# A change to a kernel

A Trainium2 kernel in Tile for eight cores. Each change is traced through the code before it is run; then its result is given, and at the end why.

## The inputs

From the reference program:

~~~python
kernel_name = 'mk_metaformer_d1_conv_nhwc768_r2_ca2980'
~~~

The reference program's inputs, by name, type and shape, before any split over the cores:

~~~text
x: bfloat16 [1, 48, 48, 384]
L0_conv_qkv_w: bfloat16 [384, 1152]
L0_conv_qkv_b: bfloat16 [1152]
L0_conv_proj_w: bfloat16 [384, 384]
L0_conv_proj_b: bfloat16 [384]
L0_conv_rel_pos_h: bfloat16 [95, 32]
L0_conv_rel_pos_w: bfloat16 [95, 32]
L0_ffn_Wg: bfloat16 [384, 8]
L0_ffn_bg: bfloat16 [8]
L0_ffn_W1: bfloat16 [8, 384, 1536]
L0_ffn_b1: bfloat16 [8, 1536]
L0_ffn_W2: bfloat16 [8, 1536, 384]
L0_ffn_b2: bfloat16 [8, 384]
~~~

## The kernel

This version passes the check below. Parts that the changes do not touch are left out, as marked.

~~~python
from contextlib import ExitStack
import concourse.bass as bass
from concourse import mybir
from concourse.kernels.custom_comms.mesh import (
    tile_mesh_allgather_device,
    tile_mesh_alltoall_device,
)
BF = mybir.dt.bfloat16
F32 = mybir.dt.float32
F16 = mybir.dt.float16
I32 = mybir.dt.int32
U32 = mybir.dt.uint32
ACTF = mybir.ActivationFunctionType
# ... lines 14 to 17 left out
SHIFT = 40.0
NT = 288
NSLOT = 576
HEADS = [2, 0, 1]
# ... lines 22 to 24 left out
def kernel(tc, ins, outs):
# ... lines 26 to 36 left out
    PE, ACT, DVE, POOL = (mybir.EngineType.PE, mybir.EngineType.Activation, mybir.EngineType.DVE,
                          mybir.EngineType.Pool)
    es = ExitStack()
    with es:
        const = es.enter_context(tc.sbuf_pool(name="const", bufs=1))
        early = es.enter_context(tc.sbuf_pool(name="early", bufs=1))
        wts = es.enter_context(tc.sbuf_pool(name="wts", bufs=1))
        es_c = ExitStack()
        attc = es_c.enter_context(tc.sbuf_pool(name="attc", bufs=1))
        stat = es_c.enter_context(tc.sbuf_pool(name="stat", bufs=3))
        ppool = es_c.enter_context(tc.sbuf_pool(name="ppool", bufs=3))
# ... lines 48 to 58 left out
        qb = pre.tile([96, 1], BF, name="qb")
# ... lines 60 to 78 left out
        wp = early.tile([96, 4, 384], BF, name="wp")
        nc.sync.dma_start(out=wp[:], in_=proj_w.rearrange("(g d) f -> d g f", d=96))
        bv = early.tile([96, 4], BF, name="bv")
        with nc.allow_non_contiguous_dma(reason="tiny"):
            nc.sync.dma_start(out=bv[:], in_=qkv_b[768:1152].rearrange("(g d) -> d g", d=96))
        pbT = early.tile([128, 3], BF, name="pbT")
        with nc.allow_non_contiguous_dma(reason="tiny"):
            nc.sync.dma_start(out=pbT[:], in_=proj_b.rearrange("(n p) -> p n", p=128))
        pb = early.tile([1, 384], BF, name="pb")
# ... lines 88 to 90 left out
        bgt = early.tile([96, 8], BF, name="bgt")
        nc.sync.dma_start(out=bgt[:], in_=bg[:].partition_broadcast(96))
        b1in = early.tile([96, 128], BF, name="b1in")
        nc.sync.dma_start(out=b1in[:], in_=b1.rearrange("e (n p) -> (e n) p", p=128))
        b2in = early.tile([24, 128], BF, name="b2in")
        nc.sync.dma_start(out=b2in[:], in_=b2.rearrange("e (n p) -> (e n) p", p=128))
        xloc = early.tile([96, 3, 384], BF, name="xloc")
        xv = x.rearrange("(hf t q s j) c -> q hf s j t c", hf=2, t=3, q=3, s=8, j=16)
        for qq in range(3):
            for h2 in range(2):
                p0 = qq * 32 + h2 * 16
                nc.sync.dma_start(out=xloc[p0:p0 + 16, :, :],
# ... lines 103 to 115 left out
        identh = const.tile([128, 128], F16, name="identh")
        nhalf = const.tile([128, 9], F32, name="nhalf")
        jrev = pre.tile([95, 95], BF, name="jrev")
        zer = attc.tile([128, 297], BF, name="zer")
        junk = pre.tile([128, 512], BF, name="junk")
        relT = pre.tile([96, 24, 96], BF, name="relT")
        relW = pre.tile([96, 48, 96], BF, name="relW")
        kaug = attc.tile([128, 3, 2304], F16, name="kaug")
        qaug = attc.tile([128, 3, 1152], F16, name="qaug")
        vaug = attc.tile([128, 18, 3, 33], F16, name="vaug")
        attn = attc.tile([128, 9, 96], F16, name="attn")
        half1 = attc.tile([128, 3, 9, 33], F32, name="half1")
        okt = attc.tile([128, 3, 9], F32, name="okt")
        xT = pre.tile([128, 3, 2304], F16, name="xT")
        qst = pre.tile([96, 1152], F16, name="qst")
        kst = pre.tile([96, 2304], F16, name="kst")
        ones = early.tile([128, 128], BF, name="ones")
        upper = early.tile([96, 96], BF, name="upper")
        iota576 = early.tile([96, NSLOT], F16, name="iota576")
# ... lines 135 to 141 stand in the diff
        wpg = early.tile([96, 4, 2, 8], F16, name="wpg")
        xg = early.tile([96, 3, 8], F32, name="xg")
        recv = early.tile([128, 9, 96], F16, name="recv")
        def windows(a, n, w):
            return bass.AP(a.tensor, a.offset, [a.ap[0], [1, n], [1, w]])
        lnst = {}
        def ln_stats(c):
            mv = stat.tile([128, 3, 2], F32, name="mv")
            st = stat.tile([128, 3, 6], F32, name="st")
            for k in range(3):
                nc.vector.bn_stats(out=st[:, k, :], in_=xt[c][:, k, :])
            for k in range(3):
                nc.vector.bn_aggr(out=mv[:, k, :], in_=st[:, k, :])
            rs = stat.tile([128, 3], F32, name="rs")
            nc.vector.tensor_scalar(rs[:], mv[:, :, 1], 1e-6, None, op0=ALU.add)
            nc.gpsimd.tensor_tensor(out=rs[:], in0=rs[:], in1=nhalf[:, 0:3], op=ALU.pow)
            lnst[c] = (mv, rs)
        def ln_norm(c):
            mv, rs = lnst[c]
            xn = pre.tile([128, 3, 384], F16, name="xn", bufs=3)
            for k in range(3):
                nc.vector.tensor_scalar(xn[:, k, :], xt[c][:, k, :], mv[:, k, 0:1], rs[:, k:k + 1],
                                  op0=ALU.subtract, op1=ALU.mult)
            lnst[c] = xn
# ... lines 166 to 173 left out
        def k_evac(ps, c):
            cs = slice(c * 384, (c + 1) * 384)
            if c == 0:
                nc.vector.tensor_scalar(kaug[96:128, 2, cs], ps[64:96, :], SCALE, None, op0=ALU.mult)
            nc.vector.tensor_scalar(kst[:, cs], ps[0:96, :], SCALE, None, op0=ALU.mult)
            for hh in HEADS[1 if c == 0 else 0:]:
                nc.gpsimd.tensor_copy(kaug[96:128, hh, cs], kst[32 * hh:32 * hh + 32, cs])
        def v_evac(ps, c):
            nc.vector.tensor_copy(vaug[:, 3 * c:3 * c + 3, :, 0:32], ps.rearrange("p k (h d) -> p k h d", h=3))
        qv = qaug[:, :, :].rearrange("p h (i w) -> p w h i", w=48)
        qs = qst[:, :].rearrange("p (i w) -> p w i", w=48)
        def relh_mms(pss, col, i0, n):
            for i in range(i0, i0 + n):
                for hh in pss:
                    r = slice(32 * hh, 32 * hh + 32)
                    nc.tensor.matmul(pss[hh][0:96, col + (i - i0) * 48:col + (i - i0 + 1) * 48], relT[r, 23 - i, :],
                                     qst[r, 48 * i:48 * i + 48], start=True, stop=True)
        def relw_mms(pss, col, w0, n):
            for w in range(w0, w0 + n):
                for hh in pss:
                    r = slice(32 * hh, 32 * hh + 32)
                    nc.tensor.matmul(pss[hh][0:96, col + (w - w0) * 24:col + (w - w0 + 1) * 24], relW[r, 47 - w, :],
                                     qs[r, w, :], start=True, stop=True)
        def relw_evac(ps, hh, w0, n):
            nc.vector.tensor_tensor(out=qv[0:96, w0:w0 + n, hh, :], in0=ps[:, 0:24 * n].rearrange("p (w i) -> p w i", i=24),
                                    in1=qv[0:96, w0:w0 + n, hh, :], op=ALU.add)
        with tc.manual_schedule(engines={PE, ACT, DVE, POOL}):
            nc.gpsimd.memset(identf[:], 1.0)
            nc.gpsimd.affine_select(out=identf[:], in_=identf[:], pattern=[[-1, 128]], compare_op=ALU.is_equal,
                                    fill=0.0, base=0, channel_multiplier=1)
            nc.gpsimd.memset(jrev[:], 1.0)
            nc.gpsimd.affine_select(out=jrev[:], in_=jrev[:], pattern=[[1, 95]], compare_op=ALU.is_equal,
                                    fill=0.0, base=-94, channel_multiplier=1)
            nc.gpsimd.memset(nhalf[:], -0.5)
            nc.gpsimd.memset(relT[:, :, 48:96], 0.0)
            nc.gpsimd.memset(relW[:, :, 0:48], 0.0)
            nc.gpsimd.memset(vaug[:, :, :, 32:33], 1.0)
# ... lines 211 to 213 left out
            nc.vector.tensor_copy(identh[:], identf[:])
            nc.vector.tensor_tensor(
                out=kaug[0:96, 2, :].rearrange("p (a b) -> p a b", a=48),
                in0=ident[0:96, 0:48].unsqueeze(2).broadcast_to([96, 48, 48]),
                in1=ident[0:96, 48:96].unsqueeze(1).broadcast_to([96, 48, 48]), op=ALU.add)
            turn = [0]
            def bank(dt=F32, at=None):
                if at is None:
# ... lines 222 to 228 stand in the diff
                if at is not None:
                    spare = bank(at=at)
                    for _ in range(n):
                        nc.tensor.matmul(spare[:], junk[:, 0:128], junk[:], start=True, stop=True)
                    return
                for _ in range(n):
                    nc.tensor.matmul(warm[:], junk[:, 0:128], junk[:], start=True, stop=True)
            keep_warm(5)
            pr = bank(BF)
            nc.tensor.transpose(pr[0:96, 0:95], relw_in[:].rearrange("p a b -> p (a b)"), jrev[:])
            nc.tensor.transpose(pr[0:96, 96:143], relA_in[:].rearrange("p a b -> p (a b)"), jrev[0:47, 48:95])
            nc.scalar.copy(relW[:, :, 48:96], windows(pr[0:96, 0:1], 48, 48))
            nc.scalar.copy(relT[:, :, 0:24], windows(pr[0:96, 96:97], 24, 24))
            keep_warm(6)
            pr2 = bank(BF)
            nc.tensor.transpose(pr2[0:96, 0:47], relB_in[:].rearrange("p a b -> p (a b)"), jrev[0:47, 48:95])
            nc.scalar.copy(relT[:, :, 24:48], windows(pr2[0:96, 0:1], 24, 24))
            keep_warm(13)
            def st_tr(c):
                xn = lnst[c]
                for cb in range(3):
                    ps = bank(F16)
                    for k in range(3):
                        nc.tensor.transpose(ps[:, k * 128:(k + 1) * 128], xn[:, k, cb * 128:(cb + 1) * 128], identh[:])
                    (nc.scalar.copy if c < 2 else nc.vector.tensor_copy)(xT[:, cb, c * 384:(c + 1) * 384], ps[:, 0:384])
            def q_mm(c):
                cs = slice(c * 384, (c + 1) * 384)
                ps = bank()
# ... lines 257 to 264 stand in the diff
                k_mms(pk[0:96, 0:384], c)
                k_evac(pk[:, 0:384], c)
# ... lines 267 to 273 stand in the diff
            ln_stats(2)
            st_tr(0)
            ln_norm(1)
            keep_warm(2)
            q_mm(0)
            ln_norm(2)
# ... lines 280 to 313 stand in the diff
            w01 = {0: bank(at=2), 1: bank(at=3)}
# ... lines 315 to 337 stand in the diff
            nc.gpsimd.affine_select(out=upper[:], in_=ones[0:96, 0:96], pattern=[[1, 96]], compare_op=ALU.is_gt, fill=0.0,
                                    base=0, channel_multiplier=-1)
            nc.gpsimd.iota(iota576[:], [[1, NSLOT]], base=0, channel_multiplier=0, allow_small_or_imprecise_dtypes=True)
            nc.gpsimd.iota(iota8[:], [[1, 8]], base=0, channel_multiplier=0, allow_small_or_imprecise_dtypes=True)
            es_p.close()
            spool = es_q.enter_context(tc.psum_pool(name="spool", bufs=3, reuse_waits="tile"))
            misc = es_q.enter_context(tc.psum_pool(name="misc", bufs=1, reuse_waits="tile"))
            todo = []
            def t_tr(c, cb):
                xn = lnst[c]
                ps = misc.tile([128, 3, 128], F16, name="mtr", tag="m")
                for k in range(3):
                    nc.tensor.transpose(ps[:, k, :], xn[:, k, cb * 128:(cb + 1) * 128], identh[:])
                nc.vector.tensor_copy(xT[:, cb, c * 384:(c + 1) * 384], ps[:].rearrange("p a b -> p (a b)"))
            def t_k(c):
                ps = misc.tile([128, 384], F32, name="mk", tag="m")
                k_mms(ps[0:96, :], c)
                k_evac(ps[:], c)
            def t_v(c):
                ps = misc.tile([128, 3, 96], F32, name="mvv", tag="m")
# ... lines 358 to 360 left out
            for c in range(3, 6):
                for cb in range(3):
                    todo.append(lambda c=c, cb=cb: t_tr(c, cb))
                todo.append(lambda c=c: t_k(c))
                todo.append(lambda c=c: t_v(c))
            todo[4] = lambda: (t_tr(3, 2), ln_norm(4))
            todo[6] = lambda: (t_v(3), ln_stats(5))
            todo[9] = lambda: (t_tr(4, 2), ln_norm(5))
            def p_b():
                ps = misc.tile([128, 128], BF, name="mb", tag="m")
# ... lines 371 to 374 left out
            wgf = attc.tile([128, 3, 8], F32, name="wgf")
            cmean = attc.tile([128, 128], F32, name="cmean")
            def p_wg():
                nc.gpsimd.memset(cmean[:], 1.0 / 384.0)
                nc.vector.tensor_copy(wgf[:], wgt[:])
            def p_wg2():
                ps = misc.tile([128, 8], F32, name="mg", tag="m")
                for n in range(3):
                    nc.tensor.matmul(ps[:], cmean[:], wgf[:, n, :], start=n == 0, stop=n == 2)
                nc.vector.tensor_tensor(out=wgc[:], in0=wgf[:], in1=ps[:].unsqueeze(1).broadcast_to([128, 3, 8]), op=ALU.subtract)
                nc.vector.tensor_copy(wgh[:, 0, :, :], wgc[:])
                nc.vector.tensor_tensor(out=wgh[:, 1, :, :], in0=wgc[:], in1=wgh[:, 0, :, :], op=ALU.subtract)
            wpTs, xrTs = {}, {}
            def p_wpg(gg):
                wpT = attc.tile([128, 3, 96], BF, name="wpT")
                ps = misc.tile([128, 3, 96], BF, name="mwt", tag="m")
                for n in range(3):
                    nc.tensor.transpose(ps[:, n, :], wp[:, gg, n * 128:(n + 1) * 128], ident[0:96, 0:96])
                nc.vector.tensor_copy(wpT[:], ps[:])
                wpTs[gg] = wpT
            def p_wpg2(gg):
                wpT = wpTs[gg]
                ps = misc.tile([96, 2, 8], F32, name="mwg", tag="m")
                for n in range(3):
                    nc.tensor.matmul(ps[:], wpT[:, n, :], wgh[:, :, n, :], start=n == 0, stop=n == 2)
                nc.vector.tensor_copy(wpgf[:, gg, :], ps[:, 0, :])
                nc.vector.tensor_tensor(out=wpgf[:, gg, :], in0=wpgf[:, gg, :], in1=ps[:, 1, :], op=ALU.add)
                nc.vector.tensor_copy(wpg[:, gg, 0, :], wpgf[:, gg, :])
# ... lines 403 to 409 stand in the diff
                nc.vector.tensor_copy(xrT[:], ps[:])
# ... lines 411 to 421 stand in the diff
            def s_tile(ti):
                us = tiles[ti]
                sp = spool.tile([128, 1024], F32, name="sp")
                sps[ti] = sp
                i = 0
                while i < len(us):
                    hh, kb, q = us[i]
                    j = i
                    while j < len(us) and us[j][:2] == (hh, kb) and j // 4 == i // 4:
                        j += 1
# ... lines 432 to 439 stand in the diff
                        accs[hh] = misc.tile([128, 9, 33], F32, name="acc", bufs=1)
                        nc.tensor.matmul(accs[hh][:].rearrange("p a b -> p (a b)"), ident[:], zer[:], start=True, stop=False,
                                         skip_group_check=True)
                    nc.tensor.matmul(accs[hh][:, q, :], pts[ti][:, i * 128:(i + 1) * 128], vaug[:, kb, hh, :], start=False,
                                     stop=kb % 9 == 8 and q == 8, skip_group_check=True)
                    if kb == 8 and q == 8:
                        nc.vector.tensor_copy(half1[:, hh, :, :], accs[hh][:])
                    if kb == 17 and q == 8:
                        full = stat.tile([128, 9, 33], F32, name="full", bufs=1)
                        nc.vector.tensor_tensor(out=full[:], in0=accs[hh][:], in1=half1[:, hh, :, :], op=ALU.add)
                        rl = stat.tile([128, 9], F32, name="rl")
                        nc.vector.reciprocal(rl[:], full[:, :, 32])
# ... lines 452 to 461 stand in the diff
                if ti + 2 < len(tiles):
# ... lines 463 to 468 stand in the diff
                        if not todo:
                            es_r.close()
# ... lines 471 to 477 stand in the diff
            okf = attc.tile([128, 27], BF, name="okf")
# ... lines 479 to 486 stand in the diff
            nc.vector.tensor_scalar(bad[:], tot[:], 128.0 * 27.0, None, op0=ALU.not_equal)
        es_q.close()
        flag = nc.values_load(bad[0:1, 0:1], engines=[PE, ACT, DVE, POOL, mybir.EngineType.SP], min_val=0, max_val=1,
                              skip_runtime_bounds_check_because="the flag is 0 or 1")
        with tc.If(flag, preferred_fallthrough_block=False):
            with tc.psum_pool(name="fs", bufs=1) as fs, tc.psum_pool(name="ft", bufs=1) as ft, \
                    tc.sbuf_pool(name="fb", bufs=1) as fb:
                qfl = qaug[:].rearrange("p h t -> p (h t)")
                kfl = kaug[:].rearrange("p h t -> p (h t)")
                vfl = vaug[:].rearrange("p k h d -> p k (h d)")
                afl = attn[:].rearrange("p q f -> p (q f)")
                with tc.For_i(0, 3) as hh:
                    with tc.For_i(0, 9) as q:
# ... lines 500 to 506 left out
                        nc.vector.tensor_scalar(nm[:, 0:1], nm[:, 0:1], -1.0, None, op0=ALU.mult)
                        prow = fb.tile([128, 2304], F16, name="prow")
                        nc.scalar.activation(out=prow[:], in_=srow[:], func=ACTF.Exp, bias=nm[:, 0:1])
                        pv = ft.tile([128, 33], F32, name="pv")
                        for kb in range(18):
                            ptp = ft.tile([128, 128], F16, name="ptp")
                            nc.tensor.transpose(ptp[:], prow[:, kb * 128:(kb + 1) * 128], identh[:])
                            pts = fb.tile([128, 128], F16, name="pts", bufs=2)
                            nc.vector.tensor_copy(pts[:], ptp[:])
                            nc.tensor.matmul(pv[:], pts[:], vfl[:, kb, bass.ds(hh * 33, 33)], start=kb == 0, stop=kb == 17)
                        nc.vector.reciprocal(nm[:, 1:2], pv[:, 32:33])
                        nc.vector.tensor_scalar(afl[:, bass.ds(q * 96 + hh * 32, 32)], pv[:, 0:32], nm[:, 1:2], None,
                                                op0=ALU.mult)
# ... lines 520 to 522 left out
        mo = es.enter_context(tc.sbuf_pool(name="mo", bufs=1))
        x2 = mo.tile([96, 3, 384], F32, name="x2")
        xs = mo.tile([128, 3, NSLOT + NT], BF, name="xs")
        y = mo.tile([128, 3, NSLOT + NT], F16, name="y")
        gt = mo.tile([128, 5, 288], F16, name="gt")
        yes = [mo.tile([128, 3, NT], F16, name=f"ye{k}") for k in range(2)]
        mv2 = mo.tile([96, 3, 2], F32, name="mv2")
        rs2 = mo.tile([96, 3], F32, name="rs2")
        lg = mo.tile([96, 3, 8], F32, name="lg")
        mx = mo.tile([96, 3, 8], F32, name="mx")
        mi = mo.tile([96, 3, 8], U32, name="mi")
        mif = mo.tile([96, 3, 2], F32, name="mif")
        cnt = mo.tile([1, 16], I32, name="cnt")
        pos = mo.tile([96, 3, 2], F32, name="pos")
        gv = mo.tile([96, 3, 2], F32, name="gv")
        ex = mo.tile([96, 3, 8], F32, name="ex")
        sm = mo.tile([96, 3], F32, name="sm")
        es_t = ExitStack()
        rt = es_t.enter_context(tc.sbuf_pool(name="rt", bufs=1))
        aT = rt.tile([96, 4, 288], F16, name="aT")
# ... lines 543 to 568 stand in the diff
                    nc.tensor.transpose(pa[:, k, :], recv[:, 3 * T + k, :], identh[:])
                dst = aT[:, :, 96 * T:96 * T + 96].rearrange("p g (q j) -> p q g j", q=3)
                src = pa[:].rearrange("p q (g j) -> p q g j", g=4)
                if T == 1:
                    nc.scalar.copy(dst, src)
                else:
                    nc.vector.tensor_copy(dst, src)
# ... lines 576 to 601 stand in the diff
            gtm = rt.tile([96, 3, 2, 8], BF, name="gtm")
            sel = rt.tile([96, 3, 16], BF, name="sel")
            io = iota8[:].unsqueeze(1).unsqueeze(1).broadcast_to([96, 3, 2, 8])
            ix = mif[:].unsqueeze(3).broadcast_to([96, 3, 2, 8])
            nc.vector.tensor_tensor(out=oh[:], in0=io, in1=ix, op=ALU.is_equal)
            nc.vector.tensor_tensor(out=gtm[:], in0=io, in1=ix, op=ALU.is_gt)
            nc.vector.tensor_tensor(out=sel[:, :, 0:8], in0=oh[:, :, 0, :], in1=oh[:, :, 1, :], op=ALU.add)
            nc.vector.tensor_tensor(out=sel[:, :, 8:16], in0=gtm[:, :, 0, :], in1=gtm[:, :, 1, :], op=ALU.add)
            ppos = pp.tile([96, 3, 8], F32, name="ppos", tag="d", bufs=1)
            for T in range(3):
                ops = [(upper[:], sel[:, T, 0:8])] + [(ones[0:96, 0:96], sel[:, t, 0:8]) for t in range(T)] + \
                      [(ones[0:96, 0:96], sel[:, t, 8:16]) for t in range(3)]
                for i, (l, r) in enumerate(ops):
                    nc.tensor.matmul(ppos[:, T, :], l, r, start=i == 0, stop=i == len(ops) - 1)
# ... lines 616 to 664 stand in the diff
                off = nc.values_load(cnt[0:1, 8 + p:9 + p], engines=[DVE], min_val=0, max_val=NSLOT,
                                     skip_runtime_bounds_check_because=skip)
                if p == 0:
                    xes[p] = xs
                else:
                    xes[p] = hpool.tile([128, 3, NT], BF, name="xe")
                    nc.vector.tensor_copy(xes[p][:], xs[:, :, bass.ds(off, NT)])
# ... lines 672 to 677 left out
                hts[p] = hpool.tile([128, 12, NT], BF, name="ht")
            def f1(p, fb):
# ... lines 680 to 682 left out
                for cb in range(3):
                    nc.tensor.matmul(ps[:].shape_from_register(sr[0]), w1t[e][:, cb, fb * 128:(fb + 1) * 128],
                                     xes[p][:, cb, 0:NT].shape_from_register(sr[0]), start=cb == 0, stop=cb == 2)
                nc.scalar.activation(out=hts[p][:, fb, :].shape_from_register(sr[1]), in_=ps[:].shape_from_register(sr[1]),
                                     func=ACTF.Gelu, bias=b1T[:, e * 12 + fb:e * 12 + fb + 1])
            def f2(p, fb, yps):
                off, sr = regs[p]
                e = p
                for cb in range(3):
                    nc.tensor.matmul(yps[cb][:].shape_from_register(sr[0]), w2t[e][:, fb, cb * 128:(cb + 1) * 128],
                                     hts[p][:, fb, :].shape_from_register(sr[0]), start=fb == 0, stop=fb == 11)
            def f2_out(p, yps):
                off, sr = regs[p]
                e = p
                for cb in range(3):
                    nc.vector.tensor_scalar(yes[p % 2][:, cb, :].shape_from_register(sr[2]), yps[cb][:].shape_from_register(sr[2]),
                                            b2T[:, e * 3 + cb:e * 3 + cb + 1], None, op0=ALU.add)
                nc.vector.tensor_copy(y[:, :, bass.ds(off, NT)], yes[p % 2][:])
            with tc.manual_schedule(engines={PE, ACT, DVE}):
                prep(0)
                prep(1)
                for fb in range(12):
# ... lines 705 to 714 stand in the diff
        es_h.close()
        fin = es.enter_context(tc.sbuf_pool(name="fin", bufs=1))
        ys = fin.tile([128, 5, 384], F16, name="ys")
        mine = fin.tile([96, 3, 384], BF, name="mine")
        ov = out.rearrange("(h t q s j) c -> t q h j s c", h=2, t=3, q=3, s=8, j=16)
        with tc.psum_pool(name="cp", bufs=2) as cp:
            for sb in range(5):
                w = min(128, NSLOT - sb * 128)
                pys = cp.tile([128, 3, 128], F16, name="pys", bufs=5)
                for cb in range(3):
                    nc.tensor.transpose(pys[0:w, cb, :], y[:, cb, sb * 128:sb * 128 + w], identh[:])
                if sb % 2:
                    nc.vector.tensor_copy(ys[0:w, sb, :], pys[0:w, :, :].rearrange("p a b -> p (a b)"))
                else:
                    nc.scalar.copy(ys[0:w, sb, :], pys[0:w, :, :].rearrange("p a b -> p (a b)"))
            for T in range(3):
                po = cp.tile([96, 384], F32, name="po", bufs=3)
                for sb in range(5):
                    w = min(128, NSLOT - sb * 128)
                    nc.tensor.matmul(po[:], gt[0:w, sb, T * 96:(T + 1) * 96], ys[0:w, sb, :], start=sb == 0, stop=sb == 4)
                nc.vector.tensor_tensor(out=mine[:, T, :], in0=po[:], in1=x2[:, T, :], op=ALU.add)
                ev = fin.tile([96, 8, 384], BF, name="ev", bufs=3)
# ... lines 737 to 741 left out
~~~

## The check

Each version is built for the chip and then run in the instruction-level simulator with its race detector on. The run must end, and the outputs must be finite and agree with the reference within bounds. A version can fail by a data race, a semaphore race, a deadlock, NaN or inf, wrong values, a read of memory that it has not written, or a refusal by the build. The simulator fills memory that was never written with NaN and refuses most reads of bytes that still belong to an earlier tile. Tile gives a tile its slot at its first write; tiles of one tag take their slots in the order in which the code first writes them, while other ready work may be reordered; a deadlock over slots is found when the kernel is built.

## Change 1, to the kernel above

~~~diff
--- before.py
+++ after.py
@@ -135,7 +135,6 @@
         iota8 = early.tile([96, 8], F32, name="iota8")
         b1T = early.tile([128, 96], F32, name="b1T")
         b2T = early.tile([128, 24], F32, name="b2T")
-        xres = early.tile([96, 3, 384], F32, name="xres")
         wgc = early.tile([128, 3, 8], F32, name="wgc")
         wgh = early.tile([128, 2, 3, 8], BF, name="wgh")
         wpgf = early.tile([96, 4, 8], F32, name="wpgf")
@@ -222,7 +221,7 @@
                     at = turn[0] % 7
                     turn[0] += 1
                 return prep.tile([128, 512 if dt == F32 else 1024], dt, name="bk", tag=f"bk{at}")
-            for k in range(7):
+            for k in (4, 5, 0, 1, 2, 3, 6):
                 bank(at=k)
             warm = bank(at=7)
             def keep_warm(n, at=None):
@@ -257,8 +256,7 @@
                 for n in range(3):
                     nc.tensor.matmul(ps[0:96, 0:384], wqkv[:, n, 0, :], xT[:, n, cs], start=n == 0, stop=n == 2)
                 nc.scalar.activation(out=qst[:, cs], in_=ps[0:96, 0:384], func=ACTF.Identity, bias=qb[:, :])
-                nc.scalar.activation(out=qaug[96:128, 2, cs], in_=ps[64:96, 0:384], func=ACTF.Identity, bias=qb[64:96, :])
-                for hh in range(2):
+                for hh in HEADS:
                     nc.gpsimd.tensor_copy(qaug[96:128, hh, cs], qst[32 * hh:32 * hh + 32, cs])
             def k_mm(c, at=None):
                 pk = bank(at=at)
@@ -267,7 +265,7 @@
             def st_v(c, at=None):
                 ps = bank(at=at)
                 v_mms(ps[:, 0:288].rearrange("p (k f) -> p k f", k=3), c)
-                nc.scalar.copy(vaug[:, 3 * c:3 * c + 3, :, 0:32], ps[:, 0:288].rearrange("p (k h d) -> p k h d", k=3, h=3))
+                nc.vector.tensor_copy(vaug[:, 3 * c:3 * c + 3, :, 0:32], ps[:, 0:288].rearrange("p (k h d) -> p k h d", k=3, h=3))
             ln_stats(0)
             ln_stats(1)
             ln_norm(0)
@@ -280,34 +278,35 @@
             keep_warm(2)
             st_tr(1)
             keep_warm(2)
+            st_tr(2)
             q_mm(1)
+            q_mm(2)
             k_mm(0)
-            keep_warm(2)
-            st_tr(2)
-            keep_warm(2)
-            q_mm(2)
             st_v(0)
-            ln_stats(3)
+            k_mm(1)
+            st_v(1)
             def rel_h(ps, hh, i0, n):
                 nc.scalar.copy(qaug[0:96, hh, 48 * i0:48 * (i0 + n)], ps[0:96, 0:48 * n])
             ln_stats(4)
-            k_mm(1, 7)
-            st_v(1, 6)
             ra = {2: bank(at=0), 0: bank(at=2), 1: bank(at=3)}
+            rb = {2: bank(at=1), 0: bank(at=4), 1: bank(at=5)}
+            c6, c7 = bank(at=6), bank(at=7)
             relh_mms(ra, 0, 0, 10)
-            rb = {2: bank(at=1), 0: bank(at=4), 1: bank(at=5)}
             relh_mms(rb, 0, 10, 10)
-            c20 = {2: bank(at=6), 0: bank(at=7)}
-            relh_mms(c20, 0, 20, 4)
-            relw_mms(c20, 192, 42, 6)
+            relh_mms({2: c6, 0: c7}, 0, 20, 4)
+            for k in range(6):
+                if k < 4:
+                    relh_mms({1: c7}, 192 + 48 * k, 20 + k, 1)
+                relw_mms({2: c6}, 192 + 24 * k, 42 + k, 1)
             rel_h(ra[2], 2, 0, 10)
             rel_h(rb[2], 2, 10, 10)
-            rel_h(c20[2], 2, 20, 4)
+            rel_h(c6, 2, 20, 4)
             for hh in range(2):
-                rel_h(ra[hh], hh, 0, 10)
+                nc.vector.tensor_copy(qaug[0:96, hh, 0:480], ra[hh][0:96, 0:480])
             for hh in range(2):
                 rel_h(rb[hh], hh, 10, 10)
-            rel_h(c20[0], 0, 20, 4)
+            for hh in range(2):
+                nc.scalar.copy(qaug[0:96, hh, 960:1152], c7[0:96, 192 * hh:192 * hh + 192])
             wa = {2: bank(at=0)}
             relw_mms(wa, 0, 0, 21)
             wb = {2: bank(at=1)}
@@ -315,23 +314,38 @@
             for k in range(21):
                 relw_mms(wb, 24 * k, 21 + k, 1)
                 relw_mms(w01, 24 * k, k, 1)
-            relw_evac(c20[2][0:96, 192:], 2, 42, 6)
+            relw_evac(c6[0:96, 192:], 2, 42, 6)
             relw_evac(wa[2][0:96, :], 2, 0, 21)
             relw_evac(wb[2][0:96, :], 2, 21, 21)
-            c1 = {1: bank(at=6)}
-            w23 = {0: bank(at=4), 1: bank(at=5)}
-            relh_mms(c1, 0, 20, 4)
-            for k in range(21):
-                relw_mms(w23, 24 * k, 21 + k, 1)
-            relw_mms(c1, 192, 42, 6)
-            rel_h(c1[1], 1, 20, 4)
             relw_evac(w01[0][0:96, :], 0, 0, 21)
             relw_evac(w01[1][0:96, :], 1, 0, 21)
-            relw_evac(c20[0][0:96, 192:], 0, 42, 6)
-            relw_evac(c1[1][0:96, 192:], 1, 42, 6)
+            first = {0: [bank(at=0), bank(at=1)]}
+            for k in range(2):
+                nc.tensor.matmul(first[0][k][:], kaug[:, 2, 0:128], qaug[:, 2, 512 * k:512 * k + 512], start=True, stop=True)
+            w23 = {0: bank(at=4), 1: bank(at=5)}
+            c6 = bank(at=6)
+            for k in range(6):
+                relw_mms({0: c6}, 24 * k, 42 + k, 1)
+                relw_mms({1: w23[1]}, 24 * k, 21 + k, 1)
+            for k in range(6):
+                relw_mms({1: c6}, 144 + 24 * k, 42 + k, 1)
+                relw_mms({0: w23[0]}, 24 * k, 21 + k, 1)
+            for k in range(6, 21):
+                relw_mms(w23, 24 * k, 21 + k, 1)
+            first[1] = [bank(at=2), bank(at=3)]
+            nc.tensor.matmul(first[1][0][:, 0:128], kaug[:, 2, 0:128], qaug[:, 2, 1024:1152], start=True, stop=True)
+            nc.tensor.matmul(first[1][0][:, 128:512], kaug[:, 2, 128:256], qaug[:, 2, 0:384], start=True, stop=True)
+            nc.tensor.matmul(first[1][1][:], kaug[:, 2, 128:256], qaug[:, 2, 384:896], start=True, stop=True)
             for hh in range(2):
                 relw_evac(w23[hh][0:96, :], hh, 21, 21)
-            ln_norm(3)
+            for hh in range(2):
+                relw_evac(c6[0:96, 144 * hh:], hh, 42, 6)
+            ln_stats(3)
+            pts = {}
+            for ti in range(2):
+                pts[ti] = ppool.tile([128, 1024], BF, name="pt")
+                for k in range(2):
+                    nc.scalar.activation(out=pts[ti][:, 512 * k:512 * k + 512], in_=first[ti][k][:], func=ACTF.Exp, bias=-SHIFT)
             for hh in range(2):
                 nc.gpsimd.tensor_copy(kaug[0:96, hh, :], kaug[0:96, 2, :])
             nc.gpsimd.memset(ones[:], 1.0)
@@ -403,7 +417,7 @@
                 nc.vector.tensor_tensor(out=wpg[:, gg, 1, :], in0=wpgf[:, gg, :], in1=wpg[:, gg, 0, :], op=ALU.subtract)
             bvh = early.tile([96, 4], F16, name="bvh")
             def p_xT(T):
-                xrT = early.tile([128, 3, 96], BF, name=f"xrT{T}")
+                xrT = attc.tile([128, 3, 96], BF, name="xrT")
                 ps = misc.tile([128, 3, 96], BF, name="mxt", tag="m")
                 for n in range(3):
                     nc.tensor.transpose(ps[:, n, :], xloc[:, T, n * 128:(n + 1) * 128], ident[0:96, 0:96])
@@ -411,11 +425,30 @@
                 xrTs[T] = xrT
                 if T == 0:
                     nc.vector.tensor_copy(bvh[:], bv[:])
-            posts = [p_b, p_wg, p_wg2]
+            rrow = early.tile([1, 2, 384], BF, name="rrow")
+            def p_row():
+                ps = misc.tile([1, 384], F32, name="mrow", tag="m")
+                for gg in range(4):
+                    nc.tensor.matmul(ps[:], bv[:, gg:gg + 1], wp[:, gg, :], start=gg == 0, stop=False)
+                nc.tensor.matmul(ps[:], ones[0:1, 0:1], pb[:], start=False, stop=True)
+                nc.vector.tensor_copy(rrow[:, 0, :], ps[:])
+                nc.vector.tensor_tensor(out=rrow[:, 1, :], in0=ps[:], in1=rrow[:, 0, :], op=ALU.subtract)
+            def p_xT2(T):
+                xrT = xrTs[T]
+                pg = misc.tile([96, 2, 8], F32, name="mxg", tag="m")
+                for n in range(3):
+                    nc.tensor.matmul(pg[:], xrT[:, n, :], wgh[:, :, n, :], start=n == 0, stop=False)
+                for n in range(3):
+                    nc.tensor.matmul(pg[:], pbT[:, n:n + 1].broadcast_to([128, 96]), wgh[:, :, n, :], start=False, stop=False)
+                for gg in range(4):
+                    nc.tensor.matmul(pg[:], bvh[:, gg:gg + 1].broadcast_to([96, 96]), wpg[:, gg, :, :], start=False, stop=gg == 3)
+                nc.vector.tensor_copy(xg[:, T, :], pg[:, 0, :])
+                nc.vector.tensor_tensor(out=xg[:, T, :], in0=xg[:, T, :], in1=pg[:, 1, :], op=ALU.add)
+            posts = [p_b, p_wg, p_wg2, p_row]
             for gg in range(4):
                 posts += [lambda gg=gg: p_wpg(gg), lambda gg=gg: p_wpg2(gg)]
             for T in range(3):
-                posts += [lambda T=T: p_xT(T)]
+                posts += [lambda T=T: p_xT(T), lambda T=T: p_xT2(T)]
             units = [(hh, kb, q) for half in range(2) for hh in HEADS for kb in range(9 * half, 9 * half + 9) for q in range(9)]
             tiles = [units[u0:u0 + 8] for u0 in range(0, len(units), 8)]
             accs, sps = {}, {}
@@ -432,8 +465,6 @@
                     nc.tensor.matmul(sp[:, i * 128:j * 128], kaug[:, hh, kb * 128:(kb + 1) * 128],
                                      qaug[:, hh, q * 128:(q + j - i) * 128], start=True, stop=True)
                     i = j
-            s_tile(0)
-            s_tile(1)
             def pv_tile(ti):
                 for i, (hh, kb, q) in enumerate(tiles[ti]):
                     if kb % 9 == 0 and q == 0:
@@ -452,10 +483,10 @@
                         nc.gpsimd.tensor_copy(okt[:, hh, :], full[:, :, 32])
                         nc.vector.tensor_tensor(out=attn[:, :, 32 * hh:32 * hh + 32], in0=full[:, :, 0:32],
                                                 in1=rl[:].unsqueeze(2).broadcast_to([128, 9, 32]), op=ALU.mult)
-            pts = {}
-            slots = [0, 2] + list(range(4, 34, 2))
+            slots = [0, 2, 4, 6, 8, 12, 14, 16, 18, 19, 22, 24, 25, 27, 28, 32, 34]
+            pslots = [35, 36, 38, 39, 42, 43, 45, 46, 48, 49, 52, 53, 54, 55, 56, 57, 58, 59]
             for ti in range(len(tiles) + 1):
-                if ti < len(tiles):
+                if 2 <= ti < len(tiles):
                     n = len(tiles[ti]) * 128
                     pts[ti] = ppool.tile([128, 1024], BF, name="pt")
                     nc.scalar.activation(out=pts[ti][:, 0:n], in_=sps.pop(ti)[:, 0:n], func=ACTF.Exp, bias=-SHIFT)
@@ -463,6 +494,8 @@
                     s_tile(ti + 2)
                 if ti > 0:
                     pv_tile(ti - 1)
+                if ti == 1:
+                    ln_norm(3)
                 if True:
                     if todo and ti in slots:
                         todo.pop(0)()
@@ -471,7 +504,7 @@
                             late = es.enter_context(tc.sbuf_pool(name="late", bufs=1, side="right"))
                             for e in (5, 6, 7):
                                 load_expert(e, late)
-                    elif posts and ti >= 33 and ti % 2 == 1:
+                    elif posts and ti in pslots:
                         posts.pop(0)()
             while posts:
                 posts.pop(0)()
@@ -479,8 +512,13 @@
             lall = okt[:].rearrange("p a b -> p (a b)")
             nc.vector.tensor_scalar(okf[:], lall, LMIN, None, op0=ALU.is_ge)
             nc.vector.scalar_tensor_tensor(out=okf[:], in0=lall, scalar=LMAX, in1=okf[:], op0=ALU.is_le, op1=ALU.mult)
+            spare = spool.tile([128, 1024], F32, name="sp")
+            for _ in range(7):
+                nc.tensor.matmul(spare[:, 0:512], identh[:], kaug[:, 0, 0:512], start=True, stop=True)
             pok = misc.tile([1, 27], F32, name="pok", tag="m")
             nc.tensor.matmul(pok[:], ones[:, 0:1], okf[:], start=True, stop=True)
+            for _ in range(3):
+                nc.tensor.matmul(spare[:, 0:512], identh[:], kaug[:, 0, 0:512], start=True, stop=True)
             bad = attc.tile([1, 1], I32, name="bad")
             tot = attc.tile([1, 1], F32, name="tot")
             nc.vector.tensor_reduce(out=tot[:], in_=pok[:], axis=AX.X, op=ALU.add)
@@ -543,26 +581,13 @@
         xnb = rt.tile([96, 3, 384], BF, name="xnb")
         s1 = rt.tile([96, 3, NSLOT], F16, name="s1")
         s2 = rt.tile([96, 3, NSLOT], BF, name="s2")
-        with tc.psum_pool(name="pp", bufs=2) as pp:
-            pxr = pp.tile([96, 384], F32, name="pxr", tag="a")
-            for gg in range(4):
-                nc.tensor.matmul(pxr[:], bv[:, gg:gg + 1].broadcast_to([96, 96]), wp[:, gg, :], start=gg == 0, stop=False)
-            nc.tensor.matmul(pxr[:], ones[0:1, 0:96], pb[:], start=False, stop=True)
-            for T in range(3):
-                nc.vector.tensor_tensor(out=xres[:, T, :], in0=pxr[:], in1=xloc[:, T, :], op=ALU.add)
-            for T in range(3):
-                pg = pp.tile([96, 2, 8], F32, name="pg", tag="b", bufs=3)
-                for n in range(3):
-                    nc.tensor.matmul(pg[:], xrTs[T][:, n, :], wgh[:, :, n, :], start=n == 0, stop=False)
-                for n in range(3):
-                    nc.tensor.matmul(pg[:], pbT[:, n:n + 1].broadcast_to([128, 96]), wgh[:, :, n, :], start=False, stop=False)
-                for gg in range(4):
-                    nc.tensor.matmul(pg[:], bvh[:, gg:gg + 1].broadcast_to([96, 96]), wpg[:, gg, :, :], start=False, stop=gg == 3)
-                nc.vector.tensor_copy(xg[:, T, :], pg[:, 0, :])
-                nc.vector.tensor_tensor(out=xg[:, T, :], in0=xg[:, T, :], in1=pg[:, 1, :], op=ALU.add)
-            spare = pp.tile([128, 384], F32, name="spare", tag="a")
-            for _ in range(12):
-                nc.tensor.matmul(spare[:], ones[0:96, :], wp[:, 0, :], start=True, stop=True)
+        with tc.psum_pool(name="pp", bufs=2) as pp, tc.manual_schedule(engines={PE, ACT, DVE, POOL}):
+            spare = pp.tile([128, 512], F32, name="spare", tag="c", bufs=1)
+            for _ in range(5):
+                nc.tensor.matmul(spare[:, 0:384], ones[0:96, :], wp[:, 0, :], start=True, stop=True)
+            nc.gpsimd.memset(xs[:, :, NSLOT:], 0.0)
+            for t in yes:
+                nc.gpsimd.memset(t[:], 0.0)
             for T in range(3):
                 pa = pp.tile([96, 3, 128], F16, name="pa", tag="b", bufs=3)
                 for k in range(3):
@@ -576,26 +601,28 @@
             plg = pp.tile([96, 3, 8], F32, name="plg", tag="c", bufs=1)
             for T in range(3):
                 pj = pp.tile([96, 384], F32, name="pj", tag="a")
+                for k in range(2):
+                    nc.tensor.matmul(pj[:], ones[0:1, 0:96], rrow[:, k, :], start=k == 0, stop=False)
                 for gg in range(4):
-                    nc.tensor.matmul(pj[:], aT[:, gg, 96 * T:96 * T + 96], wp[:, gg, :], start=gg == 0, stop=gg == 3)
+                    nc.tensor.matmul(pj[:], aT[:, gg, 96 * T:96 * T + 96], wp[:, gg, :], start=False, stop=gg == 3)
+                nc.vector.tensor_tensor(out=x2[:, T, :], in0=pj[:], in1=xloc[:, T, :], op=ALU.add)
+                st2 = mo.tile([96, 6], F32, name="st2", bufs=2)
+                nc.vector.bn_stats(out=st2[:], in_=x2[:, T, :])
+                nc.vector.bn_aggr(out=mv2[:, T, :], in_=st2[:])
+                nc.vector.tensor_scalar(rs2[:, T:T + 1], mv2[:, T, 1:2], 1e-5, None, op0=ALU.add)
+                nc.gpsimd.tensor_tensor(out=rs2[:, T:T + 1], in0=rs2[:, T:T + 1], in1=nhalf[0:96, 0:1], op=ALU.pow)
+            for T in range(3):
                 for gg in range(4):
                     for k in range(2):
                         nc.tensor.matmul(plg[:, T, :], aT[:, gg, 96 * T:96 * T + 96], wpg[:, gg, k, :], start=gg + k == 0,
                                          stop=gg == 3 and k == 1)
-                nc.vector.tensor_tensor(out=x2[:, T, :], in0=pj[:], in1=xres[:, T, :], op=ALU.add)
-                st2 = mo.tile([96, 6], F32, name="st2", bufs=2)
-                nc.vector.bn_stats(out=st2[:], in_=x2[:, T, :])
-                nc.vector.bn_aggr(out=mv2[:, T, :], in_=st2[:])
-            nc.vector.tensor_scalar(rs2[:], mv2[:, :, 1], 1e-5, None, op0=ALU.add)
-            nc.gpsimd.tensor_tensor(out=rs2[:], in0=rs2[:], in1=nhalf[0:96, 0:3], op=ALU.pow)
-            nc.gpsimd.memset(xs[:, :, NSLOT:], 0.0)
-            for t in yes:
-                nc.gpsimd.memset(t[:], 0.0)
             nc.vector.tensor_tensor(out=lg[:], in0=plg[:], in1=xg[:], op=ALU.add)
+            nc.vector.tensor_scalar(xnb[:, 0, :], x2[:, 0, :], mv2[:, 0, 0:1], rs2[:, 0:1], op0=ALU.subtract, op1=ALU.mult)
             nc.vector.tensor_tensor(out=lg[:], in0=lg[:], in1=rs2[:].unsqueeze(2).broadcast_to([96, 3, 8]), op=ALU.mult)
             nc.vector.tensor_tensor(out=lg[:], in0=lg[:], in1=bgt[:].unsqueeze(1).broadcast_to([96, 3, 8]), op=ALU.add)
             for T in range(3):
                 nc.vector.max(out=mx[:, T, :], in_=lg[:, T, :])
+            for T in range(3):
                 nc.vector.max_index(out=mi[:, T, :], in_max=mx[:, T, :], in_values=lg[:, T, :])
             nc.vector.tensor_copy(mif[:], mi[:, :, 0:2])
             oh = rt.tile([96, 3, 2, 8], BF, name="oh")
@@ -616,49 +643,52 @@
             pcnt = pp.tile([128, 16], F32, name="pcnt", tag="c", bufs=1)
             for T in range(3):
                 nc.tensor.matmul(pcnt[:], ones[0:96, :], sel[:, T, :], start=T == 0, stop=T == 2)
+            nc.vector.tensor_tensor(out=ex[:], in0=mx[:], in1=mx[:, :, 0:1].broadcast_to([96, 3, 8]), op=ALU.subtract)
+            for T in range(1, 3):
+                nc.vector.tensor_scalar(xnb[:, T, :], x2[:, T, :], mv2[:, T, 0:1], rs2[:, T:T + 1], op0=ALU.subtract, op1=ALU.mult)
+            nc.scalar.activation(out=ex[:], in_=ex[:], func=ACTF.Exp)
+            nc.scalar.activation(out=sm[:], in_=ex[:, :, 0], func=ACTF.Gelu)
             pm = rt.tile([96, 3, 2, 8], F32, name="pm")
             nc.vector.tensor_tensor(out=pm[:], in0=ppos[:].unsqueeze(2).broadcast_to([96, 3, 2, 8]), in1=oh[:], op=ALU.mult)
             nc.vector.tensor_reduce(out=pos[:], in_=pm[:], axis=AX.X, op=ALU.add)
             nc.vector.tensor_scalar(cnt[:, 0:8], pcnt[0:1, 0:8], 1.0, None, op0=ALU.max)
             nc.vector.tensor_copy(cnt[:, 8:16], pcnt[0:1, 8:16])
-            for T in range(3):
-                nc.vector.tensor_scalar(xnb[:, T, :], x2[:, T, :], mv2[:, T, 0:1], rs2[:, T:T + 1], op0=ALU.subtract, op1=ALU.mult)
-            for T in range(3):
-                nc.vector.tensor_scalar(s1[:, T, :], iota576[:], pos[:, T, 0:1], None, op0=ALU.is_equal)
-                nc.vector.scalar_tensor_tensor(out=s2[:, T, :], in0=iota576[:], scalar=pos[:, T, 1:2], in1=s1[:, T, :],
-                                               op0=ALU.is_equal, op1=ALU.add)
-            nc.vector.tensor_tensor(out=ex[:], in0=mx[:], in1=mx[:, :, 0:1].broadcast_to([96, 3, 8]), op=ALU.subtract)
-            nc.scalar.activation(out=ex[:], in_=ex[:], func=ACTF.Exp)
+            for half in range(2):
+                hs = slice(half * 288, half * 288 + 288)
+                for T in range(3):
+                    nc.vector.tensor_scalar(s1[:, T, hs], iota576[:, hs], pos[:, T, 0:1], None, op0=ALU.is_equal)
+                    nc.vector.scalar_tensor_tensor(out=s2[:, T, hs], in0=iota576[:, hs], scalar=pos[:, T, 1:2],
+                                                   in1=s1[:, T, hs], op0=ALU.is_equal, op1=ALU.add)
+                pgx = [pp.tile([128, 288], F32, name="pgx", tag="b", bufs=3) for cb in range(3)]
+                for T in range(3):
+                    for cb in range(3):
+                        nc.tensor.matmul(pgx[cb][:], xnb[:, T, cb * 128:(cb + 1) * 128], s2[:, T, hs],
+                                         start=T == 0, stop=T == 2)
+                for cb in range(3):
+                    nc.scalar.copy(xs[:, cb, hs], pgx[cb][:])
             nc.vector.tensor_reduce(out=sm[:], in_=ex[:], axis=AX.X, op=ALU.add)
             nc.vector.reciprocal(sm[:], sm[:])
             nc.vector.tensor_tensor(out=gv[:], in0=ex[:, :, 0:2], in1=sm[:].unsqueeze(2).broadcast_to([96, 3, 2]), op=ALU.mult)
-            for half in range(2):
-                for cb in range(3):
-                    pgx = pp.tile([128, 288], F32, name="pgx", tag="b", bufs=3)
-                    for T in range(3):
-                        nc.tensor.matmul(pgx[:], xnb[:, T, cb * 128:(cb + 1) * 128], s2[:, T, half * 288:(half + 1) * 288],
-                                         start=T == 0, stop=T == 2)
-                    if (half + cb) % 2 == 0:
-                        nc.vector.tensor_copy(xs[:, cb, half * 288:(half + 1) * 288], pgx[:])
-                    else:
-                        nc.scalar.copy(xs[:, cb, half * 288:(half + 1) * 288], pgx[:])
-            for T in range(3):
-                g2 = rt.tile([96, NSLOT], F16, name="g2", bufs=2)
-                nc.vector.tensor_scalar(s1[:, T, :], iota576[:], pos[:, T, 0:1], gv[:, T, 0:1], op0=ALU.is_equal, op1=ALU.mult)
-                nc.vector.tensor_scalar(g2[:], iota576[:], pos[:, T, 1:2], gv[:, T, 1:2], op0=ALU.is_equal, op1=ALU.mult)
-                nc.vector.tensor_tensor(out=s1[:, T, :], in0=s1[:, T, :], in1=g2[:], op=ALU.add)
-                pgt = pp.tile([128, 5, 96], F16, name="pgt", tag="a")
-                for sb in range(5):
-                    w = min(128, NSLOT - sb * 128)
-                    nc.tensor.transpose(pgt[0:w, sb, :], s1[:, T, sb * 128:sb * 128 + w], identh[0:96, 0:96])
-                nc.vector.tensor_copy(gt[:, 0:4, T * 96:(T + 1) * 96], pgt[:, 0:4, :])
-                nc.vector.tensor_copy(gt[0:64, 4, T * 96:(T + 1) * 96], pgt[0:64, 4, :])
         es_t.close()
         skip = "counts of 288 tokens over 8 experts are in range by construction"
         es_h = ExitStack()
         hpool = es_h.enter_context(tc.sbuf_pool(name="hpool", bufs=2))
         with tc.psum_pool(name="fp", bufs=4) as fp, tc.psum_pool(name="fq", bufs=1) as fq:
             hts, regs, xes = {}, {}, {}
+            def gates(T):
+                g1 = hpool.tile([96, NSLOT], F16, name="g1", bufs=1)
+                g2 = hpool.tile([96, NSLOT], F16, name="g2", bufs=1)
+                nc.vector.tensor_scalar(g1[:], iota576[:], pos[:, T, 0:1], gv[:, T, 0:1], op0=ALU.is_equal, op1=ALU.mult)
+                nc.vector.tensor_scalar(g2[:], iota576[:], pos[:, T, 1:2], gv[:, T, 1:2], op0=ALU.is_equal, op1=ALU.mult)
+                nc.vector.tensor_tensor(out=g1[:], in0=g1[:], in1=g2[:], op=ALU.add)
+                return g1
+            def scatter(T, g1):
+                pgt = fq.tile([128, 5, 96], F16, name="pgt")
+                for sb in range(5):
+                    w = min(128, NSLOT - sb * 128)
+                    nc.tensor.transpose(pgt[0:w, sb, :], g1[:, sb * 128:sb * 128 + w], identh[0:96, 0:96])
+                nc.vector.tensor_copy(gt[:, 0:4, T * 96:(T + 1) * 96], pgt[:, 0:4, :])
+                nc.vector.tensor_copy(gt[0:64, 4, T * 96:(T + 1) * 96], pgt[0:64, 4, :])
             def prep(p):
                 n = nc.values_load(cnt[0:1, p:p + 1], engines=[PE, ACT, DVE], min_val=1, max_val=NT,
                                    skip_runtime_bounds_check_because=skip)
@@ -705,10 +735,14 @@
                     f1(0, fb)
                 for p in range(8):
                     yps = [fq.tile([128, NT], F32, name=f"f2_{cb}") if p < 7 else fp.tile([128, NT], F32, name="f1") for cb in range(3)]
+                    if 1 <= p <= 3:
+                        g1 = gates(p - 1)
                     for fb in range(12):
                         if p < 7:
                             f1(p + 1, fb)
                         f2(p, fb, yps)
+                    if 1 <= p <= 3:
+                        scatter(p - 1, g1)
                     if p < 6:
                         prep(p + 2)
                     f2_out(p, yps)
~~~

### Trace

1. Hunks in order.
 - `xres` (early, 4608 B) goes.
 - The first calls of `bk0..bk6` are reordered.
 - `q_mm`: `qaug[96:128, 2]` is now filled by GpSimd over `HEADS`. `st_v` evacuates on VectorE.
 - Prologue: new order of `st_tr`, `q_mm`, `k_mm`, `st_v`; `c6`, `c7` at banks 6, 7 replace `c20`.
 - Relative-position part: `c1` goes, a new `c6` is shared by heads 0 and 1, `first` tiles sit in banks 0-3, and `pts[0..1]` are exponentiated early. `ln_stats(3)` and `ln_norm(3)` move.
 - Posts: `xrT` moves to attc; `rrow`, `p_row`, `p_xT2`, new `slots` and `pslots`.
 - `s_tile(0)` and `s_tile(1)` go; an `sp` spare is added near `pok`.
 - `pp` becomes manually scheduled; bias enters `pj` through `rrow`; `rs2` is per T; `s1/s2/pgx` run in halves; gates move to the expert phase with `g1`, `g2`, `pgt`.

2. Removed names. `xres` was read only by the old `x2` line, now `in1=xloc[:, T, :]`. `xrTs` was read only in the old `pp`; its reader is now `p_xT2`. In SBUF, early changes by -4608 - 3·576 + 1536 = -4800 B and attc grows 576 B; hpool grows 2304 B. No region grows beyond what early gives back.

3. q path. `qst[64:96]` to `qaug[96:128, 2]` is a GpSimd SBUF copy, legal since neither side is PSUM. `q_mm(0..2)` covers 1152 columns before the `first` matmuls, and `st_tr(2)` follows `ln_norm(2)`. The fill is complete.

4. Head 2 scores. Units 0-7 are (2,0,0..7), matching `qaug[:, 2, 512*k:512*k+512]` with `kaug[:, 2, 0:128]`. Units 8-15 are (2,0,8) and (2,1,0..6): columns 0:128 take q 1024:1152, columns 128:512 take q 0:384, and the second bank takes 384:896, which is q 3..6. `kaug` columns 0:256 come from `k_mm(0)`. All three head-2 `relw_evac` calls precede these matmuls.

5. Relative-position columns. The old `c7` has head 0 in 0:192 and head 1 in 192+48k for k 0..3, so 192:384. The copy reads `192 * hh:192 * hh + 192`, which agrees. The old `c6` has relh in 0:192 and relw in 192:336; `c6[0:96, 192:]` reads 144 of these. In the new `c6`, head 0 fills 0:144 and head 1 fills 144:288, and `c6[0:96, 144 * hh:]` agrees. `w23` gets k 0..5 for head 1, 0..5 for head 0, then 6..20 for both: 21 each.

6. Can two row tiles meet in one bank? Heads use partitions `32 * hh`, hence different row tiles. `relh_mms({2: c6, 0: c7}, 0, 20, 4)` ends with head 0 into `c7`; the next matmul is `relh_mms({1: c7}, 192, 20, 1)`, row tile 1 into the same bank. The Trainium skill (PSUM) says that different row tiles must not write one bank at the same time and that software must see to it. The removed code gave each head its own tile. At the new `c6` one row-tile-1 matmul into `w23[1]` separates head 0's last write from head 1's first; at `c7` nothing does. Columns are disjoint and each matmul is a lone `start=True, stop=True`, so no sum is lost by cleared bits. Both writes are on the TensorE queue, and the skill has matmuls start and complete in program order, but starts a few ns apart still overlap. On the chip this is a hazard; whether the simulator's detector models two matmuls of one queue as a conflict is not printed. It stays open as the main risk.

7. Bank reuse. `first[0]` at 0, 1 follows `wa`, `wb`, read by `relw_evac`. `w23` at 4, 5 follows `rb[0]`, `rb[1]`, read on ScalarE. The new `c6` follows the old one's two readers. `first[1]` at 2, 3 follows `w01`, read by VectorE. Each reader is written earlier and none waits on a later matmul, so no cycle forms.

8. Exp pipeline. `s_tile` starts at ti=0 with tile 2; `2 <= ti` guards `sps.pop`, so every pop has an entry. `ppool` has 3 slots: `pts[3]` at ti=3 needs `pts[0]`, last read by `pv_tile(0)` at ti=1. The banks in spool and misc are 3·2 + 1 + 1 = 8.

9. Todo schedule. `todo[4]` is `t_tr(3, 2)` and `todo[6]` is `t_v(3)`, so two entries precede the loop (their lines are left out) and 2 + 15 = 17 entries meet 17 slots. By index, `t_k(3)` runs at ti=12, `t_k(4)` at 22, `t_k(5)` at 32, `t_v(5)` at 34. Key block 9 is unit 243, tile 30, scored at ti=28; block 12 is tile 33, at ti=31; block 15 is unit 297, tile 37, at ti=35 and consumed by `pv_tile` at ti=38. All are in time. The first two entries run at ti=0 and 2; block 6 (unit 54, tile 6) is scored at ti=4.

10. Layer norm. Statistics run 0, 1, 2, 4, 3, 5 with 3 slots: 4 takes 0's, 3 takes 1's, 5 takes 2's, each already normalised. `ln_norm(3)` at ti=1 precedes its transposes at ti=4. `ln_norm(4)` is at ti=8, before ti=16.

11. Posts. 4 + 8 + 6 = 18 entries meet 18 `pslots`, all after ti=34. `p_xT2` needs `wgh` (`p_wg2`), `wpg` (`p_wpg2`) and `bvh` (`p_xT(0)`), all earlier. `xrT` and `wpT` have one slot each and are read before their next write. `p_row` gives a [1,384] sum, split into high and low bf16 parts. `ones[0:1, 0:96]` spreads both over 96 rows of `pj`, so `x2` keeps its value.

12. The added `spare` takes an `sp` slot and reads written `identh` and `kaug`; nobody reads it.

13. `pp` pool: a 2, b 3, c 1, d 1 make 7 banks. Tag c runs spare, `plg`, `pcnt`; `pcnt` waits for `lg`'s read, which VectorE issues before anything needing `pcnt`. Tag b runs three `pa`, then three `pgx` per half; half 1 waits for ScalarE copies of half 0, which need only half-0 matmuls. `plg` groups run one after another, so their start flags harm nothing. The Gelu into `sm` reads exp(0)=1 and is overwritten by the later reduce, a tracked order. `rs2[:, T:T+1]` is powered by GpSimd in SBUF, legal.

14. Expert phase: fp 4, fq 3 + 1 for `pgt` (960 B) make 8 banks. `gates(p-1)` for p = 1..3 covers T = 0..2, and `scatter` comes before the next `gates`. `pos` and `gv` live in `mo`, so closing `es_t` does not free them. The last slot block has w=64, so `gt[0:64, 4]` is all that is read.

15. Weighing. Indices, slots, counts and banks close everywhere. The one open point is step 6: adjacent writes from row tiles 0 and 1 into `c7`, a possible bank conflict (B). The two writes stand in one in-order queue on disjoint columns, and the next access from another engine, the `c7` copy, waits on the tile. The riskiest data change, `first`, is closed by `relw_evac(wb[2][0:96, :], 2, 21, 21)` standing before it. The forecast is a pass, with the row-tile conflict as the rival.

Verdict before the run: it passes the check (chance of passing: 69 in 100).

### Result

The version failed with a data race.

~~~text
concourse.bass_interp.WorkerRaceCondition: Worker process crashed during simulation: 1 (exit code 1), 2 (exit code 1), 3 (exit code 1), 4 (exit code 1), 5 (exit code 1), 6 (exit code 1), 7 (exit code 1), 8 (exit code 1)
Worker 1 raised bass_rust.PsumBankConflict: PSUM bank conflict (core 0): PE WRITE(bk_448) and the earlier PE WRITE(bk_448) both use PSUM bank 7, partitions 0-31, and nothing orders them: the earlier instruction is PE instruction #322 and engine PE is only synchronized with PE instructions through #186. PSUM collision: two Tensor Engine matmuls from different row tiles (stationary operands at SBUF partitions 0 and 32, tiling mode 32x128) write the same PSUM bank quadrant (partitions 0-95 and 0-95) without ordering. The PE array runs different row tiles of one tiling mode concurrently; on trn2 t [cut]
Prior Instruction I-516 :  PE Matmult out=[dt.float32@bk_448_set+144:[[512, 96], [1, 48]]] in=[dt.float16@qst_203_set+1104:[[1152, 32], [1, 48]], dt.bfloat16@relT_194_set:[[2304, 32], [1, 96]]] start_tensor_calc=True stop_tensor_calc=True tile_size=(32, 128) tile_position=(0, 0) ldweights=False  layer=timed_kernel
Current Instruction I-517 :  PE Matmult out=[dt.float32@bk_448_set+192:[[512, 96], [1, 48]]] in=[dt.float16@qst_203_set+37824:[[1152, 32], [1, 48]], dt.bfloat16@relT_194_set+74016:[[2304, 32], [1, 96]]] start_tensor_calc=True stop_tensor_calc=True tile_size=(32, 128) tile_position=(32, 0) ldweights=False  layer=timed_kernel
Prior Instruction Traceback:
File "kernel.py", line 296, in kernel
relh_mms({2: c6, 0: c7}, 0, 20, 4)
File "kernel.py", line 188, in relh_mms
nc.tensor.matmul(pss[hh][0:96, col + (i - i0) * 48:col + (i - i0 + 1) * 48], relT[r, 23 - i, :],
~~~

## Trying a fix

Step 6 found this fault: I-516 is head 0's last matmul into `c7` (row tile 0), I-517 head 1's first (row tile 32), unordered in bank 7. The new `c6` repeats it for heads 0 and 1. Each tile needs one head, and bank 6 an evacuation between heads.

~~~diff
--- before.py
+++ after.py
@@ -296,7 +296,5 @@
             relh_mms({2: c6, 0: c7}, 0, 20, 4)
             for k in range(6):
-                if k < 4:
-                    relh_mms({1: c7}, 192 + 48 * k, 20 + k, 1)
-                relw_mms({2: c6}, 192 + 24 * k, 42 + k, 1)
+                relw_mms({2: c6, 0: c7}, 192 + 24 * k, 42 + k, 1)
             rel_h(ra[2], 2, 0, 10)
             rel_h(rb[2], 2, 10, 10)
@@ -306,6 +304,5 @@
             for hh in range(2):
                 rel_h(rb[hh], hh, 10, 10)
-            for hh in range(2):
-                nc.scalar.copy(qaug[0:96, hh, 960:1152], c7[0:96, 192 * hh:192 * hh + 192])
+            rel_h(c7, 0, 20, 4)
             wa = {2: bank(at=0)}
             relw_mms(wa, 0, 0, 21)
@@ -318,4 +315,7 @@
             relw_evac(wa[2][0:96, :], 2, 0, 21)
             relw_evac(wb[2][0:96, :], 2, 21, 21)
+            c6 = bank(at=6)
+            relh_mms({1: c6}, 0, 20, 4)
+            rel_h(c6, 1, 20, 4)
             relw_evac(w01[0][0:96, :], 0, 0, 21)
             relw_evac(w01[1][0:96, :], 1, 0, 21)
@@ -324,11 +324,7 @@
                 nc.tensor.matmul(first[0][k][:], kaug[:, 2, 0:128], qaug[:, 2, 512 * k:512 * k + 512], start=True, stop=True)
             w23 = {0: bank(at=4), 1: bank(at=5)}
-            c6 = bank(at=6)
             for k in range(6):
-                relw_mms({0: c6}, 24 * k, 42 + k, 1)
-                relw_mms({1: w23[1]}, 24 * k, 21 + k, 1)
-            for k in range(6):
-                relw_mms({1: c6}, 144 + 24 * k, 42 + k, 1)
-                relw_mms({0: w23[0]}, 24 * k, 21 + k, 1)
+                relw_mms({1: c6}, 192 + 24 * k, 42 + k, 1)
+                relw_mms(w23, 24 * k, 21 + k, 1)
             for k in range(6, 21):
                 relw_mms(w23, 24 * k, 21 + k, 1)
@@ -339,6 +335,6 @@
             for hh in range(2):
                 relw_evac(w23[hh][0:96, :], hh, 21, 21)
-            for hh in range(2):
-                relw_evac(c6[0:96, 144 * hh:], hh, 42, 6)
+            relw_evac(c7[0:96, 192:], 0, 42, 6)
+            relw_evac(c6[0:96, 192:], 1, 42, 6)
             ln_stats(3)
             pts = {}
~~~

Bank 7 now holds head 0 alone. Bank 6 passes from head 2 to head 1 only after VectorE has read it. Head 1's copy for rows 20 to 23 stands before `relw_evac(w01[1][0:96, :], 1, 0, 21)`, which adds to those rows. Columns 0:192 and 192:336 fit one bank, and no wait cycle appears. A second fault in the later rewritten parts, unreached so far, is the main risk. Chance of passing: 83 in 100.

The patched version passed the check.

The run confirms that no row-tile conflict is left in banks 6 and 7 and that the later rewritten parts pass; the patched version was not run on a chip. The patch cures the fault. It gives up head 1's share of `c7` and head 0's share of the later `c6`, and head 1's rows 20 to 23 now wait for bank 6 ahead of `first`. The `c6` mend was not tested alone. One head per tile is this patch's way and not the rule: a real wait between the two row tiles inside one tile would also order them.

## Why change 1 failed

The Trainium skill (PSUM) decides the case: different row tiles may not write one bank × quadrant at once, disjoint columns or not. Before the change `c20[0]` held head 0 alone, and `c1` took bank 6 for head 1 only after head 2's tile there had been read. The chip has the hazard too: the skill reports error 1004 at four or more fp32 columns per matmul, and these write 48.

The trace in hindsight. Step 6 found the exact pair, named both calls and cited the rule, then left it open because "whether the simulator's detector models two matmuls of one queue as a conflict is not printed". Step 15 discounted it with "one in-order queue on disjoint columns". The skill answers both points: TensorE queue order does not separate row tiles, whose matmuls run concurrently, and colliding columns need not overlap. Step 15's remark that the next access from another engine waits is beside the point, as both writers are PE.

Step 6 also treated one intervening matmul at the new `c6` as separation. That matmul is only one more entry in the queue and no wait; the mix of head 0 then head 1 in `c6` is likely the same fault, though the failing run stopped before reaching it and no run tested it alone. The patched version has neither mix.

To carry over. When a change packs matmuls of one tiling mode whose stationary operands start at different 32-partition offsets into the same quadrant of one PSUM bank, look for a real wait or an explicit drain between the two row tiles; queue order and disjoint columns do not protect them.
